# A change to a kernel

A Trainium2 kernel in raw Bass. Each change is traced through the code before it is run; then its result is given, and at the end why.

## The inputs

From the reference program:

~~~python
kernel_name = 'mk_audio_tower_d1_tok_audfeat256_r4_b17c08'
~~~

The reference program's inputs, by name, type and shape:

~~~text
x: float32 [32, 750, 64]
L0_tok_A_log: float32 [3, 64, 64]
L0_tok_D: float32 [3, 64]
L0_tok_W_dbc: float32 [3, 129, 64]
L0_tok_W_dt: float32 [3, 64, 1]
L0_tok_b_dt: float32 [3, 64]
L0_attn_Wqkv: float32 [192, 64]
L0_attn_bqkv: float32 [192]
L0_attn_Wproj: float32 [64, 64]
L0_attn_bproj: float32 [64]
L0_attn_temperature: float32 [1, 8, 1, 1]
L0_ffn_gate_w: float32 [64, 16]
L0_ffn_gate_b: float32 [16]
L0_ffn_w1: float32 [16, 64, 128]
L0_ffn_w2: float32 [16, 64, 128]
L0_ffn_w3: float32 [16, 128, 64]
~~~

## The kernel

This version passes the check below. Parts that the changes do not touch are left out, as marked.

~~~python
from contextlib import ExitStack
import concourse.bass as bass
from concourse import mybir
ALU = mybir.AluOpType
ACT = mybir.ActivationFunctionType
AXX = mybir.AxisListType.X
AXXY = mybir.AxisListType.XY
F32 = mybir.dt.float32
F32R = mybir.dt.float32r
BF16 = mybir.dt.bfloat16
I32 = mybir.dt.int32
BATCH, SEQ, C = 32, 750, 64
GROUPS, NB = 2, 8
NS = 64
# ... lines 15 to 19 left out
H, D = 8, 8
NT = 187
TP = 94
TOK = 2 * TP
QC = 2 * TOK
NQ = GROUPS * NB // 2
EARLY = [0]
QU = 8
QKVW = 216
SETUP_V = 2
NE, HID = 16, 128
CHUNKS = [(502 * i, min(502 * i + 502, 3008)) for i in range(6)]
CW = 502
QUAD = 288
FEATS = QUAD + 72
FT, FTN = 120, 3
NORM_EPS = 1e-12
PACK = [128, 128, 128, NS, H, LAYERS, LAYERS, LAYERS, LAYERS * 64, LAYERS * NS]
# ... lines 38 to 40 left out
PHASES = [(0, 0, 4), (0, 3000, 4), (0, 6000, 4), (0, 9000, 4), (1, 0, 4), (1, 3000, 4), (2, 0, 2), (2, 1496, 2)]
WIDTH = [750, 750, 748]
NP = len(PHASES)
UB = [sum(u for _, _, u in PHASES[:p]) for p in range(NP + 1)]
# ... lines 45 to 48 left out
def program(nc, a, out):
    SCALE = float(D) ** 0.25
    with ExitStack() as ctx:
        def sb(name, shape, dt=F32):
            return ctx.enter_context(nc.sbuf_tensor(name, shape, dt))
        def sem(name):
            return ctx.enter_context(nc.semaphore(name))
        pairs = [ctx.enter_context(nc.psum_tensor(f"pair{i}", [128, 1024], F32)) for i in range(4)]
        bank = [pairs[i // 2][:, 512 * (i % 2):512 * (i % 2) + 512] for i in range(8)]
        big = sb("big", [128, 24000])
        with nc.sbuf_tensor("x12", [128, 8992], F32) as x12, nc.sbuf_tensor("work", [128, 4400], F32) as work:
# ... lines 60 to 69 stand in the diff
        u = [big[:, 18000 + 3000 * i:21000 + 3000 * i] for i in range(2)]
        packed = sb("packed", [128, PACKED])
# ... lines 72 to 81 stand in the diff
        wZ = sb("wZ", [128, LAYERS, 128])
        w0pm = sb("w0pm", [128, LAYERS, 32])
        wdtr = sb("wdtr", [1, LAYERS, 128])
        AT = sb("AT", [64, LAYERS, 128])
# ... lines 86 to 97 left out
        w3 = sb("w3", [128, NE, 64])
# ... lines 99 to 112 left out
        def two(at, n, t=tmp):
            return [t[:, at + n * j:at + n * j + n] for j in range(2)]
# ... lines 115 to 119 left out
        def pick(at, rows, n, count=2):
            return [big[0:rows, at + n * j:at + n * j + n] for j in range(count)]
        qkv = [t.rearrange("p (u w) -> p u w", w=QKVW) for t in pick(0, TP, QU * QKVW)]
        qF, kF = ([t.rearrange("p (u f) -> p u f", f=FEATS) for t in pick(at, TP, QU * FEATS)] for at in (3456, 9216))
        kvm = [t.rearrange("p (k f c) -> p k f c", k=2, c=64) for t in pick(14976, FT, 4 * FTN * 64)]
        qT = [t.rearrange("p (f c) -> p f c", c=QC) for t in pick(16512, FT, FTN * QC)]
        attT = pick(18768, 128, QC)
        xn1, sq1T, sq2T = pick(19520, 128, QC, 3)
        sq = big[0:TP, 20648:20648 + QU * 128]
# ... lines 129 to 145 stand in the diff
        x_in = [sem(f"x_in{i}") for i in range(7)]
        z_p, mx_p, s_p, b_p, c_p = sem("z_p"), sem("mx_p"), sem("s_p"), sem("b_p"), sem("c_p")
        abs_a, relu_a, exp_a, log_a, one_a = sem("abs_a"), sem("relu_a"), sem("exp_a"), sem("log_a"), sem("one_a")
        dk_a, sel_a = sem("dk_a"), sem("sel_a")
# ... lines 150 to 156 left out
        cen2_p, var2_p, csq2_a, dev2_a, xn2_v = sem("cen2_p"), sem("var2_p"), sem("csq2_a"), sem("dev2_a"), sem("xn2_v")
# ... lines 158 to 162 left out
        kv_p, kv_v = sem("kv_p"), sem("kv_v")
        qt_p, qt_a = sem("qt_p"), sem("qt_a")
        at_p = sem("at_p")
        rec_a = sem("rec_a")
        att_v = sem("att_v")
        pr_p, pr_v = sem("pr_p"), sem("pr_v")
        gt_p, gt_v, gt_a = sem("gt_p"), sem("gt_v"), sem("gt_a")
# ... lines 170 to 184 stand in the diff
                      (gatew[blk, NE * k:NE * k + NE], a["gate_w"])]
        later += [(t[:, :], a[n]) for t, n in (
            (bqkv, "bqkv"), (bproj, "bproj"), (gateb, "gate_b"), (floor, "floor"), (ridx, "ridx"),
            (centering, "centering"), (averaging, "averaging"))]
        later += [(featw[:, :, :], a["featw"]), (w3[:, :, :], a["w3"])]
        PARAMS, LATER = 16 * len(first), 16 * len(later)
        X_PARTS = [(0, 750), (750, 1500), (1500, 2250), (2250, 3000), (3000, 6000), (6000, 9000), (9000, 12000)]
        DECV, DECP, DECA, DECG = 7, 7, 3, 7
# ... lines 193 to 200 stand in the diff
        def xcols(l, c, w):
            if l == 0:
                return big[:, c:c + w]
            return x12[:, 6000 * (l - 1) + c:6000 * (l - 1) + c + w]
# ... lines 205 to 234 left out
        def after(eng, sem, value):
            if value > 0:
                eng.wait_ge(sem, value)
# ... lines 238 to 247 left out
        def wait_alone(eng, sem, value):
            eng.wait_ge(sem, value)
            eng.sem_inc(waited, 1)
        block = ctx.enter_context(nc.Block())
        @block.sync
        def _(sp):
            def load(i):
                lo, hi = X_PARTS[i]
                g, at = divmod(lo, NB * SEQ)
                sp.dma_start(big[:, lo:hi], a["x"][:, g, at:at + hi - lo]).then_inc(x_in[i], 16)
            load(0)
            sp.wait_ge(params_in, PARAMS)
            for i in range(1, 7):
                load(i)
            sp.wait_ge(zeroed, 1)
            for dst, src in later:
                sp.dma_start(dst, src).then_inc(later_in, 16)
            sp.wait_ge(xa_g, STATIC * UNITS)
            sp.wait_ge(more_g, MG[NP])
# ... lines 267 to 278 stand in the diff
            pe.sem_inc(down_p, 2)
            pe.sem_inc(more_p, 1)
            def wide(dst, lhsT, rhs, w):
                pe.matmul(dst[:, 0:512], lhsT, rhs[:, 0:512], start=True, stop=True)
                return pe.matmul(dst[:, 512:w], lhsT, rhs[:, 512:w], start=True, stop=True)
# ... lines 284 to 325 left out
            def extreme_rows(p, pair):
# ... lines 327 to 330 left out
                for i in range(2 * U):
                    mm = pe.matmul(pairs[pair][32 * (i % 4):32 * (i % 4) + 32, 512 * (i // 4):512 * (i // 4) + w],
                                   w0pm[:, l, :], xcols(l, c + i * w, w), start=True, stop=True)
                mm.then_inc(dec_p, 1)
            def extremes_row(p, pair):
                pe.wait_ge(dec_v, p * DECV + 1)
                pe.matmul(pairs[pair][0:1, 0:128], smx[:, :], ident[:, :], start=True, stop=True).then_inc(dec_p, 1)
# ... lines 338 to 341 left out
            def bounds_transposed(p, pair):
                pe.wait_ge(dec_v, p * DECV + 3)
                pe.wait_ge(dec_g, p * DECG + 4)
                pe.transpose(pairs[pair][0:64, 256:384], amax2[:, :], ident[:, :]).then_inc(dec_p, 1)
            def ranks_and_quadratic(p, pair):
                l, dst = PHASES[p][0], pairs[pair]
# ... lines 348 to 350 left out
                pe.matmul(dst[0:1, 402:403], slow[:, :], ones64[:, :], start=True, stop=True).then_inc(dec_p, 1)
                pe.wait_ge(dec_g, p * DECG + 6)
                pe.matmul(dst[:, 512:640], wBTf[:, :], wCT[:, l, :], start=True, stop=True).then_inc(dec_p, 1)
            def picks(p, pair):
# ... lines 355 to 357 left out
                for i, t in enumerate((AT, wBT, wCT)):
                    mm = pe.matmul(pairs[pair][:, NS * i:NS * i + NS], t[:, l, :], onehot[:, :], start=True, stop=True)
                mm.then_inc(dec_p, 1)
            def more_slots(p):
                _, _, U = PHASES[p]
                last = UB[p + 1] - 1
                m = pe.value_load(count[0:1, p:p + 1], min_val=0, max_val=NS)
                with pe.If(m > STATIC):
                    pe.wait_ge(sc_v, STATIC * (last + 1))
                    pe.wait_ge(hc_v, STATIC * (last + 1))
                    pe.wait_ge(cor_v, min(last + 3, UNITS))
# ... lines 369 to 376 left out
                with pe.Else():
                    pe.sem_inc(more_p, 2 * MORE * U)
# ... lines 379 to 432 left out
            def attention():
# ... lines 434 to 440 left out
                def first_variance(r):
# ... lines 442 to 444 left out
                    pe.matmul(bank[1][:, 0:QC], averaging[:, :], sq1T, start=True, stop=True).then_inc(var1_p, 1)
                def second_center(r):
                    pe.wait_ge(pr_v, r + 1)
                    pe.wait_ge(xn1_v, min(r + 3, NQ))
                    after(pe, xn2_v, r)
                    center(r, bank[0], cen2_p)
                def second_variance(r):
                    pe.wait_ge(csq2_a, r + 1)
                    pe.wait_ge(pr_v, r + 1)
                    pe.matmul(bank[1][:, 0:QC], averaging[:, :], sq2T, start=True, stop=True).then_inc(var2_p, 1)
# ... lines 455 to 462 left out
                def moments(n):
# ... lines 464 to 470 left out
                    for b in range(2):
                        for f in range(FTN):
                            for p in range(2):
# ... lines 474 to 476 left out
                                mm = pe.matmul(bank[4 + n % 2][0:FT, at:at + 65],
                                               kF[r % 2][0:rows, unit, FT * f:FT * f + FT],
                                               qkv[r % 2][0:rows, unit, 143:208], start=(p == 0), stop=(p == 1))
                    mm.then_inc(kv_p, 1)
                def q_features(n):
# ... lines 482 to 487 left out
                    pe.wait_ge(qkv_v, 4 * min(r + 2, NQ))
                    for f in range(FTN):
                        t = FTN * n + f
                        after(pe, qt_a, t - 1)
                        for b in range(2):
                            for p in range(2):
                                at = TP * (2 * b + p)
                                mm = pe.transpose(bank[2 + t % 2][0:FT, at:at + TP],
                                                  qF[r % 2][:, (2 * (n % 2) + p) * 2 + b, FT * f:FT * f + FT],
                                                  ident[0:TP, 0:TP])
                        mm.then_inc(qt_p, 1)
                def attend(n):
                    pe.wait_ge(kv_v, n + 1)
                    pe.wait_ge(qt_a, FTN * n + FTN)
                    after(pe, att_v, n - 1)
                    dst = bank[5 if n % 2 else 6]
                    for k in range(2):
                        for f in range(FTN):
                            for b in range(2):
                                mm = pe.matmul(dst[64 * b:64 * b + 64, TOK * k:TOK * k + TOK],
                                               kvm[n % 2][:, k, FTN * b + f, :], qT[n % 2][:, f, TOK * b:TOK * b + TOK],
                                               start=(f == 0), stop=(f == FTN - 1))
                    mm.then_inc(at_p, 1)
                def project(r):
                    pe.wait_ge(att_v, 2 * r + 2)
                    pe.wait_ge(dev1_a, 2 * min(r + 3, NQ))
                    after(pe, dev2_a, 2 * r)
                    pe.matmul(bank[1][:, 0:QC], wproj[:, :], attT[r % 2], start=True, stop=True).then_inc(pr_p, 1)
                def gates(r):
                    pe.wait_ge(xn2_v, r + 1)
                    after(pe, dt_a, r - 1)
                    for t in range(4):
                        mm = pe.matmul(bank[7][0:TP, 2 * NE * t:2 * NE * t + 2 * NE],
                                       xs[:, QC * r + TP * t:QC * r + TP * t + TP], gatew[:, :], start=True, stop=True)
                    mm.then_inc(gt_p, 1)
                def dispatch_transposed(r):
                    pe.wait_ge(gt_v, r * GTN + GTN)
                    if r + 1 < NQ:
                        pe.wait_ge(gt_v, (r + 1) * GTN + 1)
# ... lines 527 to 540 stand in the diff
                    if att == 0:
                        project_qkv(qkvs, 2)
                        project_qkv(qkvs, 3)
                    if att is not None:
                        moments(2 * att)
                    if qkvs is not None and att != 0:
                        project_qkv(qkvs, 2)
                        project_qkv(qkvs, 3)
                    if ln2 is not None:
                        project(ln2)
                    if gate is not None:
                        gates(gate)
                    if att is not None:
# ... lines 554 to 561 stand in the diff
                        second_variance(ln2)
                    if att is not None:
                        attend(2 * att)
                    if ln1 is not None:
                        first_center(ln1)
                    if att is not None:
                        q_features(2 * att + 1)
                    if ln1 is not None:
                        first_variance(ln1)
                    if att is not None:
# ... lines 572 to 604 stand in the diff
            pe.wait_ge(params_in, PARAMS)
            for l in range(LAYERS):
                pe.matmul(bank[2][0:64, 128 * l:128 * l + 128].rearrange("p (k c) -> p k c", k=2), wtok[:, l, 1:65],
                          ident[0:64, 0:64].unsqueeze(1).to_broadcast([64, 2, 64]), start=True, stop=True)
                mm = pe.matmul(bank[3][0:64, 128 * l:128 * l + 128].rearrange("p (k c) -> p k c", k=2),
                               wtok[:, l, 65:129], ident[0:64, 0:64].unsqueeze(1).to_broadcast([64, 2, 64]),
                               start=True, stop=True)
            mm.then_inc(setup_p, 1)
            pe.wait_ge(setup_v, SETUP_V)
            for n in range(-2, UNITS):
                period(n)
            attention()
            experts()
# ... lines 618 to 624 stand in the diff
                z, d, e = pairs[0][:, 0:w], of(delta, n), E[:, 0:w]
                act.wait_ge(z_p, n + 1)
                after(act, dl_g, n)
                act.activation(e, z, ACT.Abs, bias=bdt[:, l:l + 1]).then_inc(abs_a, 1)
# ... lines 629 to 654 left out
            def spread_weights(p):
                act.wait_ge(dec_v, p * DECV + DECV)
                for j in range(STATIC):
                    for k in range(2):
                        at = NS * (k + 1) + j
                        ins = act.activation(sel[p % 2][j][k], blocks, ACT.Copy, scale=picked[p % 2][:, at:at + 1])
                ins.then_inc(sel_a, 1)
            def more_slots(p):
                l, _, U = PHASES[p]
                last = UB[p + 1] - 1
                m = act.value_load(count[0:1, p:p + 1], min_val=0, max_val=NS)
                with act.If(m > STATIC):
                    act.wait_ge(sc_v, STATIC * (last + 1))
                    with act.Fori(0, MORE) as i:
                        wait_alone(act, more_v, i * (3 * U) + MV[p])
                        for k in range(2):
                            ins = act.activation(gsel[k][:, :], blocks, ACT.Copy,
                                                 scale=picked[p % 2][:, bass.ds(i + (NS * (k + 1) + STATIC), 1)])
                        ins.then_inc(more_a, 1)
# ... lines 674 to 677 left out
                with act.Else():
                    act.sem_inc(more_a, MORE * (U + 1))
# ... lines 680 to 697 left out
            def attention():
                def first_squares(r):
                    act.wait_ge(cen1_p, r + 1)
                    after(act, var1_p, r)
                    act.activation(sq1T, bank[0][:, 0:QC], ACT.Square).then_inc(csq1_a, 1)
                def first_deviation(r):
                    act.wait_ge(var1_p, r + 1)
                    after(act, qkv_p, 4 * r)
                    act.activation(xn1, bank[1][:, 0:QC], ACT.Ln, bias=eps[:, :]).then_inc(dev1_a, 1)
                    act.wait_ge(dev1_a, 2 * r + 1)
                    act.activation(xn1, xn1, ACT.Exp, scale=-0.5).then_inc(dev1_a, 1)
                def second_squares(r):
                    act.wait_ge(cen2_p, r + 1)
                    after(act, var2_p, r)
                    act.activation(sq2T, bank[0][:, 0:QC], ACT.Square).then_inc(csq2_a, 1)
                def second_deviation(r):
                    dst = xs[:, QC * r:QC * r + QC]
                    act.wait_ge(var2_p, r + 1)
                    act.activation(dst, bank[1][:, 0:QC], ACT.Ln, bias=eps[:, :]).then_inc(dev2_a, 1)
                    act.wait_ge(dev2_a, 2 * r + 1)
                    act.activation(dst, dst, ACT.Exp, scale=-0.5).then_inc(dev2_a, 1)
# ... lines 719 to 724 left out
                def qk_norms(r):
                    act.wait_ge(nrm_v, r * NRV + 2)
                    act.activation(norm, norm, ACT.Ln).then_inc(nrm_a, 1)
                    act.wait_ge(nrm_a, r * NRA + 2)
                    act.activation(norm, norm, ACT.Exp, scale=-0.5).then_inc(nrm_a, 1)
                def k_linear(r):
                    act.wait_ge(nrm_v, r * NRV + 4)
                    act.wait_ge(ones_g, 1)
                    after(act, kv_p, 2 * (r - 1))
                    act.activation(kF[r % 2][:, :, QUAD:FEATS], qkv[r % 2][:, :, 72:144], ACT.Copy).then_inc(lin_a, 1)
                def q_linear(r):
                    act.wait_ge(nrm_v, r * NRV + 5)
                    after(act, qt_p, 2 * FTN * (r - 1))
                    act.activation(qF[r % 2][:, :, QUAD:FEATS], qkv[r % 2][:, :, 0:72], ACT.Copy).then_inc(lin_a, 1)
                def q_features(n):
                    after(act, at_p, n - 1)
                    for f in range(FTN):
                        t = FTN * n + f
                        act.wait_ge(qt_p, t + 1)
                        act.activation(qT[n % 2][:, f, :], bank[2 + t % 2][0:FT, 0:QC], ACT.Copy).then_inc(qt_a, 1)
                def reciprocal(n):
# ... lines 746 to 748 left out
                    dst = attT[r % 2][:, TOK * (n % 2):TOK * (n % 2) + TOK]
                    act.activation(dst, bank[5 if n % 2 else 6][:, TOK:2 * TOK], ACT.Ln).then_inc(rec_a, 1)
                    act.wait_ge(rec_a, 2 * n + 1)
                    act.activation(dst, dst, ACT.Exp, scale=-1.0).then_inc(rec_a, 1)
                def gate_exponentials(r):
                    act.wait_ge(gt_v, r * GTN + 3)
# ... lines 755 to 763 stand in the diff
                        gate_exponentials(gate)
                    if qkvs is not None:
                        qk_norms(qkvs)
                    if ln2 is not None:
# ... lines 768 to 775 stand in the diff
                        k_linear(qkvs)
                    if att is not None:
                        reciprocal(2 * att)
                    if qkvs is not None:
                        q_linear(qkvs)
                    if ln1 is not None:
                        first_squares(ln1)
                    if att is not None:
                        q_features(2 * att + 1)
                    if ln1 is not None:
                        first_deviation(ln1)
                    if att is not None:
                        reciprocal(2 * att + 1)
            def experts():
# ... lines 790 to 805 stand in the diff
            act.wait_ge(params_in, PARAMS)
            act.wait_ge(zeroed, 2)
            act.wait_ge(setup_v, 1)
            act.activation(A, A, ACT.Exp).then_inc(setup_a, 1)
# ... lines 810 to 812 left out
                period(n)
            attention()
            experts()
        @block.vector
# ... lines 817 to 823 stand in the diff
                v.wait_ge(blank_v, 1)
                v.wait_ge(params_in, PARAMS)
                v.tensor_scalar(A, A, 88.0, None, ALU.min)
                v.tensor_scalar(AT[:, :, :], AT[:, :, :], 88.0, None, ALU.min)
                for k in range(2):
                    blk = slice(64 * k, 64 * k + 64)
                    v.tensor_copy(w0pm[blk, :, k], w0[blk, :])
                    v.tensor_scalar(w0pm[blk, :, 2 + k], w0[blk, :], -1.0, None, ALU.mult)
                for l in range(LAYERS):
                    for k in range(2):
                        blk = slice(64 * k, 64 * k + 64)
                        ins = v.tensor_scalar(wZ[blk, l, blk], wdt[blk, l, :], w0[blk, l:l + 1], None, ALU.mult)
                ins.then_inc(setup_v, 1)
                for k in range(2):
# ... lines 838 to 844 stand in the diff
                v.tensor_copy(wCT[:, 2, :], bank[3][0:64, 256:384])
                v.wait_ge(setup_a, 2)
                v.tensor_scalar(A, A, -1.0, None, ALU.mult)
                v.tensor_scalar(AT[:, :, :], AT[:, :, :], -1.0, None, ALU.mult).then_inc(setup_v, 1)
                v.wait_ge(zeroed, 2)
            def bc(t, m):
                return t.unsqueeze(len(t.shape)).to_broadcast(list(t.shape) + [m])
            def over(t, m, at):
# ... lines 853 to 862 stand in the diff
                v.wait_ge(dec_p, p * DECP + 1)
                if U == 4:
                    src = pairs[pair][:, :].rearrange("p (b t) -> p b t", b=2)[:, :, 0:w]
# ... lines 866 to 879 left out
            def ranked_and_quadratic(p, pair):
# ... lines 881 to 885 left out
                v.tensor_tensor(mT2[p % 2][:, :], src[:, 512:640], blocks, ALU.mult).then_inc(dec_v, 1)
# ... lines 887 to 895 left out
            def product(n):
# ... lines 897 to 899 left out
                v.tensor_tensor(PT[:, 0:w], pairs[3][:, 0:w], x, ALU.mult).then_inc(p_v, 1)
            def by_delta(n):
# ... lines 902 to 904 left out
                v.tensor_tensor(pairs[3][:, 0:w], pairs[3][:, 0:w], of(delta, n), ALU.mult).then_inc(t_v, 1)
            def output(n):
                _, l, w, x = unit(n)
                v.wait_ge(t_v, n + 1)
                if l < 2:
                    after(v, yp_g, n)
                    dst, t = y0T[:, 0:w], pairs[3][:, 0:w]
                else:
                    dst, t, x = pooled(n), seqs(pairs[3], l), seqs(x, l)
                v.scalar_tensor_tensor(dst, t, dskip[:, l:l + 1], x, ALU.add, ALU.mult).then_inc(y_v, 1)
            def load(n, j):
# ... lines 916 to 919 left out
                v.tensor_tensor(bu, bu, of(u, n), ALU.mult).then_inc(bu_v, 1)
# ... lines 921 to 930 left out
            def read(n, j):
# ... lines 932 to 935 left out
                v.tensor_tensor(h, h, pairs[2][:, 0:w], ALU.mult).then_inc(hc_v, 1)
            def more_slots(p):
                l, _, U = PHASES[p]
                w = WIDTH[l]
                last = UB[p + 1] - 1
                m = v.value_load(count[0:1, p:p + 1], min_val=0, max_val=NS)
                with v.If(m > STATIC):
                    v.wait_ge(xa_g, STATIC * (last + 1))
                    with v.Fori(0, MORE) as i:
                        for q in range(U):
# ... lines 946 to 948 left out
                            v.tensor_tensor(bu, bu, of(u, UB[p] + q), ALU.mult).then_inc(more_v, 1)
# ... lines 950 to 952 left out
                            v.tensor_tensor_scan(h, dA[1][:, 0:w], bu, 0.0, ALU.mult, ALU.add).then_inc(more_v, 1)
                            wait_alone(v, more_p, i * (2 * U) + (MP[p] + 2 * q + 2))
                            wait_alone(v, more_v, at + (MV[p] + 3 * q + 2))
                            v.tensor_tensor(h, h, pairs[2][:, 0:w], ALU.mult).then_inc(more_v, 1)
                with v.Else():
                    v.sem_inc(more_v, 3 * MORE * U)
# ... lines 959 to 1002 left out
            def attention():
                def first_normalized(r):
                    v.wait_ge(dev1_a, 2 * r + 2)
                    v.tensor_tensor(xn1, bank[0][:, 0:QC], xn1, ALU.mult).then_inc(xn1_v, 1)
                def second_normalized(r):
                    dst = xs[:, QC * r:QC * r + QC]
                    v.wait_ge(dev2_a, 2 * r + 2)
                    v.tensor_tensor(dst, bank[0][:, 0:QC], dst, ALU.mult).then_inc(xn2_v, 1)
                def qkv_bias(r, i):
# ... lines 1012 to 1017 left out
                    dst = qkv[r % 2][:, 2 * i:2 * i + 2, :].rearrange("p b (k c) -> p b k c", c=72)[:, :, :, 0:64]
# ... lines 1019 to 1021 left out
                def norm_step(r, i, ins):
                    ins.then_inc(nrm_v, 1)
                    v.wait_ge(nrm_v, r * NRV + i)
                def qk_sums(r):
                    v.wait_ge(nrm_a, r * NRA + 1)
# ... lines 1027 to 1031 left out
                def qk_scale(r):
                    v.wait_ge(nrm_a, r * NRA + 3)
# ... lines 1034 to 1039 left out
                def moments(n):
                    v.wait_ge(kv_p, n + 1)
# ... lines 1042 to 1044 left out
                    v.tensor_tensor(kvm[n % 2][:, 1], src[:, :, 0:1].to_broadcast([FT, 2 * FTN, 64]), featw[:, :, :],
                                    ALU.mult).then_inc(kv_v, 1)
                def attend(n):
                    r = n // 2
                    v.wait_ge(rec_a, 2 * n + 2)
                    dst = attT[r % 2][:, TOK * (n % 2):TOK * (n % 2) + TOK]
                    v.tensor_tensor(dst, bank[5 if n % 2 else 6][:, 0:TOK], dst, ALU.mult).then_inc(att_v, 1)
                def residual(r):
                    v.wait_ge(pr_p, r + 1)
                    x = resid[:, QC * r:QC * r + QC]
                    v.scalar_tensor_tensor(x, bank[1][:, 0:QC], bproj[:, :], x, ALU.add, ALU.add).then_inc(pr_v, 1)
                def gating(r):
                    step = [0]
                    def then(ins):
                        step[0] += 1
# ... lines 1060 to 1066 stand in the diff
                    def logits():
                        v.wait_ge(gt_p, r + 1)
                        after(v, gt_v, r * GTN)
                        then(v.tensor_tensor(lg, bank[7][0:TP, 0:QU * NE].rearrange("p (u e) -> p u e", e=NE),
                                             over(gateb[0:TP, :], QU, 1), ALU.add))
                        then(v.tensor_reduce(m1, lg, AXX, ALU.max))
                        then(v.tensor_tensor(lg, lg, bc(m1, NE), ALU.subtract))
                    def first_mask():
                        then(v.scalar_tensor_tensor(eq, lg, 0.0, over(ridx[0:TP, :], QU, 1), ALU.is_equal, ALU.mult))
                        first_of(mask)
                        then(v.scalar_tensor_tensor(rest, mask, BIG_NEG, lg, ALU.mult, ALU.add))
                    def second_mask():
                        then(v.tensor_reduce(m2, rest, AXX, ALU.max))
                        then(v.tensor_tensor(eq, rest, bc(m2, NE), ALU.is_equal))
                        then(v.tensor_tensor(eq, eq, over(ridx[0:TP, :], QU, 1), ALU.mult))
                        first_of(mask2)
                    def weights():
                        v.wait_ge(gt_a, r + 1)
                        then(v.tensor_tensor(mask, mask, mask2, ALU.add))
# ... lines 1086 to 1107 stand in the diff
                        qkv_bias(qkvs, 0)
                        qkv_bias(qkvs, 1)
                    if att == 0:
                        qkv_bias(qkvs, 2)
                        qkv_bias(qkvs, 3)
                    if att is not None:
                        moments(2 * att)
# ... lines 1115 to 1129 left out
                    if ln2 is not None:
                        second_normalized(ln2)
                    if gate is not None:
                        second_mask()
                    if att is not None:
                        attend(2 * att)
                    if gate is not None:
# ... lines 1137 to 1168 stand in the diff
            attention()
            experts()
# ... lines 1171 to 1177 stand in the diff
                pool.wait_ge(log_a, n + 1)
                pool.wait_ge(relu_a, n + 1)
                pool.tensor_tensor(d, d, R[:, 0:w], ALU.add).then_inc(sum_g, 1)
            def corrected(n):
# ... lines 1182 to 1185 left out
                pool.tensor_tensor(d, d, E[:, 0:w], ALU.add).then_inc(dl_g, 1)
            def inputs(n):
                _, _, _, x = unit(n)
                pool.wait_ge(dl_g, n + 1)
                pool.tensor_tensor(of(u, n), of(delta, n), x, ALU.mult).then_inc(u_g, 1)
            def pool_output(n):
                _, l, _, _ = unit(n)
                pool.wait_ge(y_v, n + 1)
                if l < 2:
                    even, odd = halves(y0T, l)
                    pool.tensor_tensor(pooled(n), even, odd, ALU.add).then_inc(yp_g, 1)
            def add(n, j):
# ... lines 1198 to 1201 left out
                if l < 2:
                    even, odd = halves(hT[j], l)
                    pool.wait_ge(xa_g, STATIC * n + j) if n or j else None
                    pool.tensor_tensor(parts(pT, l), even, odd, ALU.add).then_inc(hf_g, 1)
                    pool.wait_ge(yp_g, n + 1)
                    pool.wait_ge(hf_g, STATIC * n + j + 1)
                    pool.tensor_tensor(pooled(n), pooled(n), parts(pT, l), ALU.add).then_inc(xa_g, 1)
                else:
                    pool.wait_ge(xa_g, STATIC * n + j)
                    pool.tensor_tensor(pooled(n), pooled(n), seqs(hT[j], l), ALU.add).then_inc(xa_g, 1)
            def bounds(p):
                l = PHASES[p][0]
                pool.wait_ge(dec_v, p * DECV + 3)
                pool.tensor_scalar(zb[:, :], nz[:, :], -1.0, bdt[:, l:l + 1], ALU.mult, ALU.add).then_inc(dec_g, 1)
# ... lines 1216 to 1219 left out
                pool.tensor_scalar(dmin[:, :], dL[:, :], de[:, :], rz[:, :], ALU.min, ALU.add).then_inc(dec_g, 1)
                pool.wait_ge(dec_g, p * DECG + 3)
                pool.tensor_scalar(amax2[:, :], A[:, l, :], dmin[:, :], None, ALU.mult).then_inc(dec_g, 1)
            def classes(p):
# ... lines 1224 to 1228 left out
                pool.tensor_scalar(wBTf[:, :], wBT[:, l, :], fast[:, :], None, ALU.mult).then_inc(dec_g, 1)
# ... lines 1230 to 1233 left out
            def more_slots(p):
                l, _, U = PHASES[p]
                last = UB[p + 1] - 1
                m = pool.value_load(count[0:1, p:p + 1], min_val=0, max_val=NS)
                with pool.If(m > STATIC):
                    pool.wait_ge(xa_g, STATIC * (last + 1))
                    with pool.Fori(0, MORE) as i:
                        for q in range(U):
# ... lines 1242 to 1244 left out
                            if l < 2:
                                even, odd = halves(hT[1], l)
                                pool.tensor_tensor(parts(pT, l), even, odd, ALU.add).then_inc(more_g, 1)
                                wait_alone(pool, more_g, i * (2 * U) + (MG[p] + 2 * q + 1))
                                pool.tensor_tensor(x, x, parts(pT, l), ALU.add).then_inc(more_g, 1)
                            else:
                                pool.tensor_tensor(x, x, seqs(hT[1], l), ALU.add).then_inc(more_g, 2)
                with pool.Else():
                    pool.sem_inc(more_g, 2 * MORE * U)
# ... lines 1254 to 1281 left out
            def attention():
                pool.wait_ge(xa_g, STATIC * UNITS)
                pool.wait_ge(more_g, MG[NP])
                for t in qkv:
                    pool.memset(t[:, :, 64:72], 1.0)
                    ins = pool.memset(t[:, :, 136:144], 1.0)
                ins.then_inc(ones_g, 1)
                for r in range(NQ):
                    def heads(at):
                        return qkv[r % 2][:, :, at:at + 64].rearrange("p u (h d) -> p u h d", d=D)
                    pool.wait_ge(nrm_v, r * NRV + 4)
                    after(pool, kv_p, 2 * (r - 1))
                    products(pool, kF[r % 2], heads(72)).then_inc(kf_g, 1)
                    if r not in EARLY:
                        pool.wait_ge(nrm_v, r * NRV + 5)
                        after(pool, qt_p, 2 * FTN * (r - 1))
# ... lines 1298 to 1309 stand in the diff
            pool.memset(ones64[:, :], 1.0)
            pool.memset(eps[:, :], LN_EPS)
            pool.memset(zero[:, :], 0.0)
            pool.memset(fscale[:, 8:16], SCALE)
            pool.memset(resid[:, :], 0.0).then_inc(zeroed, 1)
# ... lines 1315 to 1320 left out
def products(eng, dst, t):
    at = 0
    for k in range(D):
        m = D - k
        ins = eng.tensor_tensor(dst[:, :, at:at + H * m].rearrange("p u (h d) -> p u h d", d=m),
# ... lines 1326 to 1328 left out
def shape_constants():
# ... lines 1330 to 1346 left out
    dsel = np.zeros((2, 3, NE, 2 * NE), f)
# ... lines 1348 to 1400 left out
~~~

## The check

Each version is built for the chip and then run in the instruction-level simulator with its race detector on. The run must end, and the outputs must be finite and agree with the reference within bounds. A version can fail by a data race, a semaphore race, a deadlock, NaN or inf, wrong values, a read of memory that it has not written, or a refusal by the build. The simulator fills memory that was never written with NaN and refuses most reads of bytes that still belong to an earlier tile.

## Change 1, to the kernel above

~~~diff
--- before.py
+++ after.py
@@ -60,10 +60,8 @@
             pass
         w1 = sb("w1", [128, NE * HID])
         w2 = sb("w2", [128, NE * HID])
-        dsel = sb("dsel", [96, NE, 128], BF16)
         xs = sb("xs", [128, 2 * NB * TOK])
-        d3T = sb("d3T", [96, 2 * NB * TOK], BF16)
-        hidden = sb("hidden", [128, 3760])
+        hidden = sb("hidden", [128, 6288])
         resid = sb("resid", [128, 2 * NB * TOK])
         tmp = sb("tmp", [128, 3256])
         delta = [big[:, 12000 + 3000 * i:15000 + 3000 * i] for i in range(2)]
@@ -72,10 +70,8 @@
         ident, blocks, tri, slotno, temp, w0, bdt, dskip, wdt, A = (
             packed[:, at:at + n] for at, n in zip(PACK_AT, PACK))
         wdt, A = (t.rearrange("p (l n) -> p l n", l=LAYERS) for t in (wdt, A))
-        identb = sb("identb", [128, 128], BF16)
         ridx = sb("ridx", [128, NE])
         featw = sb("featw", [FT, 2 * FTN, 64])
-        dselr = sb("dselr", [96, 2 * NE])
         wtok = sb("wtok", [64, LAYERS, 129])
         wBT = sb("wBT", [64, LAYERS, 128])
         wCT = sb("wCT", [64, LAYERS, 128])
@@ -129,17 +125,18 @@
         norm = big[0:TP, 21672:21672 + QU * 16].rearrange("p (u h) -> p u h", h=16)
         lg, eq, mask, rest, mask2, ex = (t.rearrange("p (u e) -> p u e", e=NE) for t in pick(21800, TP, QU * NE, 6))
         small = big[0:TP, 22568:22600].rearrange("p (k u) -> p k u", u=QU)
-        d3 = [t.bitcast(BF16).rearrange("p (u e) -> p u e", u=QU) for t in pick(22600, TP, QU * 24)]
-        dispatchT = bank[7].bitcast(BF16)[0:96, 256:256 + QC]
+        dispatch = [t.rearrange("p (u e) -> p u e", e=NE) for t in pick(22600, TP, QU * NE)]
+        dispatchT = bank[7][0:2 * NE, 128:128 + QC]
         sT = two(0, CW)
-        wT = two(2 * CW, CW)
-        mT = pick(16000, 128, CW)
         hidT = two(0, CW, hidden) + two(2 * CW, CW, hidden)
+        xw = two(4 * CW, CW, hidden) + two(6 * CW, CW, hidden)
+        dT = two(8 * CW, QC, hidden)
+        wx = big[:, 0:NE * CW].rearrange("p (e c) -> p e c", e=NE)
+        dispatched = nc.dram_tensor("dispatched", (2, NE, 2 * NB * TOK), F32, kind="Internal").ap()
         waited = sem("waited")
         params_in = sem("params_in")
         later_in = sem("later_in")
         staged = sem("staged")
-        dsel_v = sem("dsel_v")
         zeroed = sem("zeroed")
         blank_v = sem("blank_v")
         setup_v, setup_a, setup_p = sem("setup_v"), sem("setup_a"), sem("setup_p")
@@ -170,15 +167,13 @@
         dt_p, dt_a = sem("dt_p"), sem("dt_a")
         h1_p, h2_p = sem("h1_p"), sem("h2_p")
         silu_a = sem("silu_a")
-        dw_p = sem("dw_p")
-        dw_a = sem("dw_a")
+        dw_d, wx_d, xw_g = sem("dw_d"), sem("wx_d"), sem("xw_g")
         hid_v = sem("hid_v")
         down_p = sem("down_p")
-        mix_v = sem("mix_v")
-        add_g = sem("add_g")
+        add_v = sem("add_v")
         out_d = sem("out_d")
         first = [(packed[:, :], a["packed"]), (wtok[:, :, :], a["w_tok"]), (AT[:, :, :], a["alogT"])]
-        later = [(dselr[:, :], a["dsel"])]
+        later = []
         for k in range(2):
             blk = slice(64 * k, 64 * k + 64)
             later += [(wqkv[blk, 192 * k:192 * k + 192], a["wqkv"]), (wproj[blk, blk], a["wproj"]),
@@ -193,8 +188,9 @@
         SLOT_UNITS = [MORE * n for n in UB]
         MP, MV, MG = ([1 + k * n for n in SLOT_UNITS] for k in (2, 3, 2))
         MA = [1 + MORE * (UB[p] + p) for p in range(NP + 1)]
-        NRV, NRA, GTN = 5, 3, 22
+        NRV, NRA, GTN = 5, 3, 17
         FF = NE * 2
+        SHARE = 4
         PERIODS = NQ + 5
         def stages(t):
             return [t - i if 0 <= t - i < NQ else None for i in range(6)]
@@ -267,12 +263,38 @@
             for dst, name in ((w1, "w1"), (w2, "w2")):
                 for k in range(2):
                     sp.dma_start(dst[64 * k:64 * k + 64, :], a[name]).then_inc(staged, 16)
-            for r in range(NQ):
+            def keep(r):
+                sp.wait_ge(dt_a, r + 1)
+                sp.dma_start(dispatched[:, :, QC * r:QC * r + QC].rearrange("b e c -> (b e) c"), dT[r % 2][0:2 * NE, :])\
+                    .then_inc(dw_d, 16)
+            def spread(j):
+                lo, hi = CHUNKS[j]
+                sp.wait_ge(dw_d, 16 * (-(-hi // QC)))
+                for e in range(0, NE, SHARE):
+                    if j == 0:
+                        sp.wait_ge(qt_p, 2 * FTN * NQ)
+                        sp.wait_ge(kv_p, 2 * NQ)
+                    else:
+                        sp.wait_ge(xw_g, NE * (j - 1) + e + SHARE)
+                    for b in range(2):
+                        sp.dma_start(wx[64 * b:64 * b + 64, e:e + SHARE, 0:hi - lo],
+                                     dispatched[b:b + 1, e:e + SHARE, lo:hi].to_broadcast([64, SHARE, hi - lo]))\
+                            .then_inc(wx_d, 16)
+            def store(r):
                 chunk = next(c for c, (_, hi) in enumerate(CHUNKS) if hi >= QC * r + QC)
-                sp.wait_ge(add_g, (chunk + 1) * NE + 2)
+                sp.wait_ge(add_v, chunk + 1)
                 sp.dma_start(out[:, 2 * r:2 * r + 2, :],
                              resid[:, r * QC:(r + 1) * QC].rearrange("p (b t) -> p b t", b=2)[:, :, 0:NT]
                              ).then_inc(out_d, 16)
+            for r in range(NQ - 2):
+                keep(r)
+            spread(0)
+            for r in range(NQ - 2, NQ):
+                keep(r)
+            for j in range(1, len(CHUNKS)):
+                spread(j)
+            for r in range(NQ):
+                store(r)
             sp.wait_ge(out_d, 16 * NQ)
         @block.tensor
         def _(pe):
@@ -527,14 +549,14 @@
                     after(pe, dt_a, r)
                     for t in range(4):
                         mm = pe.transpose(dispatchT[:, TP * t:TP * t + TP],
-                                          d3[r % 2][:, 2 * t:2 * t + 2, :].rearrange("p b e -> p (b e)"),
-                                          identb[0:TP, 0:TP])
+                                          dispatch[r % 2][:, 2 * t:2 * t + 2, :].rearrange("p b e -> p (b e)"),
+                                          ident[0:TP, 0:TP])
                     mm.then_inc(dt_p, 1)
                 pe.wait_ge(later_in, LATER)
                 pe.wait_ge(xa_g, STATIC * UNITS)
                 pe.wait_ge(more_g, MG[NP])
                 for t in range(PERIODS):
-                    ln1, qkvs, att, ln2, gate, dispatch = stages(t)
+                    ln1, qkvs, att, ln2, gate, last = stages(t)
                     if qkvs is not None:
                         project_qkv(qkvs, 0)
                         project_qkv(qkvs, 1)
@@ -554,8 +576,8 @@
                         moments(2 * att + 1)
                     if ln2 is not None:
                         second_center(ln2)
-                    if dispatch is not None:
-                        dispatch_transposed(dispatch)
+                    if last is not None:
+                        dispatch_transposed(last)
                     if att is not None:
                         q_features(2 * att)
                     if ln2 is not None:
@@ -572,33 +594,31 @@
                         attend(2 * att + 1)
             def experts():
                 pe.wait_ge(staged, 64)
-                pe.wait_ge(dsel_v, 1)
                 pe.wait_ge(dt_a, NQ)
                 for j, (lo, hi) in enumerate(CHUNKS):
                     w = hi - lo
                     step0 = j * FF
                     expert0 = j * NE
-                    dj = d3T[:, lo:hi]
-                    def up(weights, e, b, dst, signal):
+                    def up(weights, e, b, x, dst, signal):
                         blk = slice(64 * b, 64 * b + 64)
-                        pe.matmul(dst, weights[blk, HID * e:HID * e + HID], xs[blk, lo:hi], start=True, stop=True)\
+                        pe.matmul(dst, weights[blk, HID * e:HID * e + HID], x[blk, :], start=True, stop=True)\
                             .then_inc(signal, 1)
                     def down(e):
                         pe.wait_ge(hid_v, step0 + 2 * e + 4)
-                        pe.wait_ge(mix_v, expert0 + e + 1)
+                        if e == 0:
+                            after(pe, add_v, j - 1)
                         for b in range(2):
-                            mm = pe.matmul(bank[4 + e % 2][64 * b:64 * b + 64, 0:w], w3[:, e, :],
-                                           hidT[(2 * e + b) % 4][:, 0:w], start=True, stop=True)
+                            mm = pe.matmul(bank[4 + j % 2][64 * b:64 * b + 64, 0:w], w3[:, e, :],
+                                           hidT[(2 * e + b) % 4][:, 0:w], start=(e == 0), stop=(e == NE - 1))
                         mm.then_inc(down_p, 1)
                     for e in range(NE):
                         pe.wait_ge(silu_a, step0 + 2 * e + 2)
                         for b in range(2):
-                            up(w1, e, b, bank[b][:, 0:w], h1_p)
-                        pe.wait_ge(dw_a, expert0 + e + 1)
-                        pe.matmul(bank[6 + e % 2][:, 0:w], dsel[:, e, :], dj, start=True, stop=True).then_inc(dw_p, 1)
+                            up(w1, e, b, xs[:, lo:hi], bank[b][:, 0:w], h1_p)
+                        pe.wait_ge(xw_g, expert0 + e + 1)
                         pe.wait_ge(hid_v, step0 + 2 * e + 2)
                         for b in range(2):
-                            up(w2, e, b, bank[2 + b][:, 0:w], h2_p)
+                            up(w2, e, b, xw[e % 4][:, 0:w], bank[2 + b][:, 0:w], h2_p)
                         if e:
                             down(e - 1)
                     down(NE - 1)
@@ -618,7 +638,6 @@
         @block.scalar
         def _(act):
             act.sem_inc(silu_a, 2)
-            act.sem_inc(dw_a, 2)
             act.sem_inc(more_a, 1)
             def softplus(n):
                 _, l, w, _ = unit(n)
@@ -755,9 +774,10 @@
                     act.activation(ex, lg, ACT.Exp).then_inc(gt_a, 1)
                 def dispatch_transposed(r):
                     act.wait_ge(dt_p, r + 1)
-                    act.activation(d3T[:, QC * r:QC * r + QC], dispatchT, ACT.Copy).then_inc(dt_a, 1)
+                    after(act, dw_d, 16 * (r - 1))
+                    act.activation(dT[r % 2][0:2 * NE, :], dispatchT, ACT.Copy).then_inc(dt_a, 1)
                 for t in range(PERIODS):
-                    ln1, qkvs, att, ln2, gate, dispatch = stages(t)
+                    ln1, qkvs, att, ln2, gate, last = stages(t)
                     if qkvs is not None:
                         qk_squares(qkvs)
                     if gate is not None:
@@ -768,8 +788,8 @@
                         second_squares(ln2)
                     if att is not None:
                         q_features(2 * att)
-                    if dispatch is not None:
-                        dispatch_transposed(dispatch)
+                    if last is not None:
+                        dispatch_transposed(last)
                     if ln2 is not None:
                         second_deviation(ln2)
                     if qkvs is not None:
@@ -790,16 +810,10 @@
                 act.preload_act_table(ACT.Silu)
                 for j, (lo, hi) in enumerate(CHUNKS):
                     w = hi - lo
-                    step0 = j * FF
                     for i in range(FF):
-                        act.wait_ge(h1_p, step0 + i + 1)
-                        act.wait_ge(hid_v, step0 + i + 1)
+                        act.wait_ge(h1_p, j * FF + i + 1)
+                        act.wait_ge(hid_v, j * FF + i + 1)
                         act.activation(sT[i % 2][:, 0:w], bank[i % 2][:, 0:w], ACT.Silu).then_inc(silu_a, 1)
-                        if i % 2:
-                            e = i // 2
-                            act.wait_ge(dw_p, j * NE + e + 1)
-                            act.wait_ge(mix_v, j * NE + e + 1)
-                            act.activation(wT[e % 2][:, 0:w], bank[6 + e % 2][:, 0:w], ACT.Copy).then_inc(dw_a, 1)
             for dst, src in first:
                 act.dma_start(dst, src).then_inc(params_in, 16)
             act.preload_act_table_set("natural_log_exp_and_others")
@@ -817,7 +831,6 @@
         def _(v):
             v.sem_inc(more_v, 1)
             v.sem_inc(hid_v, 2)
-            v.sem_inc(mix_v, 2)
             def setup():
                 v.memset(w0pm[:, :, :], 0.0)
                 v.memset(wZ[:, :, :], 0.0).then_inc(blank_v, 1)
@@ -838,7 +851,6 @@
                     v.tensor_copy(wdtr[:, :, 64 * k:64 * k + 64], wdt[0:1, :, :])
                 v.tensor_scalar(dskip[:, 0:2], dskip[:, 0:2], 0.5, None, ALU.mult)
                 v.tensor_scalar(fscale[:, 0:8], temp, SCALE, None, ALU.mult)
-                v.tensor_copy(identb[:, :], ident[:, :])
                 v.wait_ge(setup_p, 1)
                 v.tensor_copy(wBT[:, :, :].rearrange("p l c -> p (l c)"), bank[2][0:64, 0:384])
                 v.tensor_scalar(wCT[:, 0:2, :].rearrange("p l c -> p (l c)"), bank[3][0:64, 0:256], 0.5, None, ALU.mult)
@@ -853,10 +865,6 @@
                 shape = list(t.shape)
                 shape.insert(at, m)
                 return t.unsqueeze(at).to_broadcast(shape)
-            def select_weights():
-                for b in range(2):
-                    ins = v.tensor_copy(dsel[:, :, 64 * b:64 * b + 64], bc(dselr[:, NE * b:NE * b + NE], 64))
-                ins.then_inc(dsel_v, 1)
             def extremes(p, pair):
                 l, _, U = PHASES[p]
                 w = WIDTH[l] // 2
@@ -1060,7 +1068,6 @@
                         ins.then_inc(gt_v, 1)
                         v.wait_ge(gt_v, r * GTN + step[0])
                     m1, first, m2, den = (small[:, k, :] for k in range(4))
-                    d = d3[r % 2]
                     def first_of(dst):
                         then(v.tensor_reduce(first, eq, AXX, ALU.max))
                         then(v.tensor_tensor(dst, eq, bc(first, NE), ALU.is_equal))
@@ -1086,22 +1093,15 @@
                         then(v.tensor_tensor(lg, ex, mask, ALU.mult))
                         then(v.tensor_reduce(den, lg, AXX, ALU.add))
                         then(v.reciprocal(den, den))
-                        then(v.tensor_tensor(lg, lg, bc(den, NE), ALU.mult))
-                    def split():
                         after(v, dt_p, r - 1)
-                        then(v.tensor_copy(d[:, :, 0:16], lg))
-                        then(v.tensor_tensor(lg, lg, d[:, :, 0:16], ALU.subtract))
-                        then(v.tensor_copy(d[:, :, 16:32], lg))
-                        then(v.tensor_tensor(lg, lg, d[:, :, 16:32], ALU.subtract))
-                        v.tensor_copy(d[:, :, 32:48], lg).then_inc(gt_v, 1)
+                        v.tensor_tensor(dispatch[r % 2], lg, bc(den, NE), ALU.mult).then_inc(gt_v, 1)
                         assert step[0] == GTN - 1
-                    return logits, first_mask, second_mask, weights, split
+                    return logits, first_mask, second_mask, weights
                 v.wait_ge(later_in, LATER)
-                select_weights()
                 for t in range(PERIODS):
                     ln1, qkvs, att, ln2, gate, _ = stages(t)
                     if gate is not None:
-                        logits, first_mask, second_mask, weights, split = gating(gate)
+                        logits, first_mask, second_mask, weights = gating(gate)
                     if ln2 is not None:
                         attend(2 * ln2 + 1)
                     if qkvs is not None:
@@ -1137,32 +1137,19 @@
                         weights()
                     if ln1 is not None:
                         first_normalized(ln1)
-                    if gate is not None:
-                        split()
                     if qkvs in EARLY:
                         q_products(qkvs)
             def experts():
                 for j, (lo, hi) in enumerate(CHUNKS):
                     w = hi - lo
-                    step0 = j * FF
-                    expert0 = j * NE
-                    def mix(e):
-                        v.wait_ge(down_p, expert0 + e + 3)
-                        v.wait_ge(dw_a, expert0 + e + 3)
-                        v.wait_ge(add_g, expert0 + e + 1)
-                        v.tensor_tensor(mT[e % 2][:, 0:w], bank[4 + e % 2][:, 0:w], wT[e % 2][:, 0:w], ALU.mult)\
-                            .then_inc(mix_v, 1)
-                    for e in range(NE):
-                        for b in range(2):
-                            i = 2 * e + b
-                            v.wait_ge(silu_a, step0 + i + 3)
-                            v.wait_ge(h2_p, step0 + i + 1)
-                            v.wait_ge(down_p, expert0 + e + 1)
-                            v.tensor_tensor(hidT[i % 4][:, 0:w], bank[2 + b][:, 0:w], sT[b][:, 0:w], ALU.mult)\
-                                .then_inc(hid_v, 1)
-                        if e:
-                            mix(e - 1)
-                    mix(NE - 1)
+                    for i in range(FF):
+                        v.wait_ge(silu_a, j * FF + i + 3)
+                        v.wait_ge(h2_p, j * FF + i + 1)
+                        v.wait_ge(down_p, j * NE + i // 2 + 1)
+                        v.tensor_tensor(hidT[i % 4][:, 0:w], bank[2 + i % 2][:, 0:w], sT[i % 2][:, 0:w], ALU.mult)\
+                            .then_inc(hid_v, 1)
+                    v.wait_ge(down_p, j * NE + NE + 2)
+                    v.tensor_tensor(resid[:, lo:hi], resid[:, lo:hi], bank[4 + j % 2][:, 0:w], ALU.add).then_inc(add_v, 1)
             setup()
             for n in range(-2, UNITS):
                 period(n)
@@ -1171,7 +1158,6 @@
         @block.gpsimd
         def _(pool):
             pool.sem_inc(more_g, 1)
-            pool.sem_inc(add_g, 2)
             def summed(n):
                 _, _, w, _ = unit(n)
                 d = of(delta, n)
@@ -1298,12 +1284,12 @@
                         products(pool, qF[r % 2], heads(0)).then_inc(qf_g, 1)
             def experts():
                 for j, (lo, hi) in enumerate(CHUNKS):
-                    expert0 = j * NE
                     for e in range(NE):
-                        pool.wait_ge(add_g, expert0 + e + 2)
-                        pool.wait_ge(mix_v, expert0 + e + 3)
-                        r = resid[:, lo:hi]
-                        pool.tensor_tensor(r, r, mT[e % 2][:, 0:hi - lo], ALU.add).then_inc(add_g, 1)
+                        pool.wait_ge(xn2_v, -(-hi // QC))
+                        pool.wait_ge(wx_d, 32 * (j * NE + e) // SHARE // 32 * 32 + 32)
+                        after(pool, h2_p, 2 * (j * NE + e - 3))
+                        pool.tensor_tensor(xw[e % 4][:, 0:hi - lo], xs[:, lo:hi], wx[:, e, 0:hi - lo], ALU.mult)\
+                            .then_inc(xw_g, 1)
             pool.memset(wqkv[:, :], 0.0)
             pool.memset(gatew[:, :], 0.0)
             pool.memset(wproj[:, :], 0.0).then_inc(zeroed, 1)
~~~

### Trace

1. The diff in order:
 - Buffers: `dsel`, `d3T`, `identb` and `dselr` go. `hidden` grows from 3760 to 6288 columns.
 - Views: `dispatch` is fp32, `dispatchT` is bank 7 rows 0:32, columns 128:504. `xw` has 4 slots and `dT` 2 in `hidden`. `wx` is `big[:, 0:8032]`. `dispatched` is in DRAM.
 - Semaphores: `dw_d`, `wx_d`, `xw_g` and `add_v` come in. `dw_p`, `dw_a`, `mix_v`, `add_g` and `dsel_v` go. GTN goes from 22 to 17.
 - SP: `keep`, `spread`, `store`.
 - PE: fp32 transposes. `up` takes its moving operand as an argument, and `down` accumulates in bank 4 + j%2.
 - ACT: copies into `dT`, and the wT copy goes.
 - DVE: `split` and `mix` go, and one add to `resid` per chunk comes in.
 - Pool: computes `xw` from `xs` and `wx`.

2. Space. Removed per partition: 4096 + 6016 + 256 + 128 = 10496 bytes. Added: 2528*4 = 10112. The tensors after the `x12`/`work` block formerly summed to 4096 + 1024 + 3008 + 1504 + 3760 = 13392 words, which equals 8992 + 4400. They now sum to 4096 + 3008 + 6288 = 13392, so `resid` still starts past `work`. Inside `hidden`, `dT` ends at 4016 + 752 = 4768, under 6288. `dispatch` ends at 22856, under 24000.

3. Does GTN = 17 match? `logits` has 3 steps, `first_mask` 1+2+1 = 4, `second_mask` 3+2 = 5, and `weights` has add, mult, reduce and reciprocal = 4. That gives 16, as `assert step[0] == GTN - 1` wants, and the last multiply makes 17. PE waits `gt_v` for `r*GTN + GTN`. Overwriting `dispatch[r%2]` needs transpose r-2 done, and `after(v, dt_p, r - 1)` gives it.

4. Bank 7: `gates` writes columns 0:128 and `dispatchT` starts at 128. PE waits `gt_v >= (r+1)*GTN+1`, so DVE has read the next logits before the transposes. `after(pe, dt_a, r)` keeps the ACT read of the earlier result ahead. Input [94, 32] with `ident[0:TP, 0:TP]` gives [32, 94], all fp32.

5. Does `wx` overwrite live attention data? Columns 0:8032 cover `qkv` (0:3456) and part of `qF`. `spread(0)` waits `qt_p >= 48` and `kv_p >= 16`. These are the last q transposes and moments (NQ = 8, FTN = 3), which themselves follow the products and linear copies of the last r. Later chunks wait `xw_g >= 16*(j-1)+e+4`, which follows the Pool reads of the four experts replaced. No live reader remains.

6. Can `spread(0)` before keep(6) deadlock? Attention for r = 7 runs in period 9 and dispatch r runs in period r+5. The ACT copy for r = 7 needs `dw_d >= 96`, which is keeps 0 to 5, all issued before `spread(0)`. Period 9 needs nothing later from SP. The order drains.

7. Experts on PE. For j = 0, `down(0)` starts both 64-row halves of bank 4; they lie in different quadrants, so one clear does not touch the other half. e = 1..15 accumulate. For j = 2, `after(pe, add_v, 1)` covers the DVE read of chunk 0. DVE waits `down_p >= 16j+18`, with 2 preset, so all 16 downs are complete. `hidT` slots are released by `down_p >= 16j + i//2 + 1`. An `xw` overwrite at n = 4 waits `h2_p >= 2`, both matmuls of n = 0; at n = 95 it waits 184, the end of n = 91. All counts agree.

8. What can meet the new DMA waits? `keep(r)` adds 16 to the single `dw_d`. keep(0) is issued after `dt_a >= 1`. ACT's copy for r = 1 calls `after(act, dw_d, 0)`, which waits for nothing, so keep(1) is issued after `dt_a >= 2` with keep(0) possibly in flight. The copy for r = 2 into `dT[0]` waits `dw_d >= 16`. The increments may come 8 from keep(0) and 8 from keep(1). The Trainium skill, "DMA: Bandwidth & Descriptors", says a DMA's engines finish independently, completion is not FIFO per issuing engine, and two DMAs in flight on one semaphore can fill each other's count. Nothing printed makes keep(1) follow keep(0)'s completion.

9. Middle and last trips repeat this. For r = 5, ACT waits 64 with keep(4) possibly issued beside keep(3), a possible total of 80. For r = 7 it waits 96, while SP may still sit in `spread(0)`; six keeps total exactly 96 if keep(6) is not yet issued. `spread(0)` waits `dw_d >= 32` after six keeps were issued; keep(5) may be unfinished, though ACT's own waits bound how far the earlier ones lag. `spread(1)` needs 48.

10. `wx_d` is the sharper case. `spread(0)` issues 4 groups of 2 DMAs, and once `qt_p` and `kv_p` are met nothing separates them: 8 DMAs, total 128. Pool's expression evaluates left to right as (n//4)*32+32. For n = 0 it waits `wx_d >= 32`, n = 4 waits 64, and n = 12 waits 128. The first wait should mean both halves of experts 0:4 have landed, yet any mixture of the 8 DMAs supplies 32. Pool would then read `wx[:, 0]` with one half missing. For j = 1, e = 0, `xw_g >= 4` follows only that same weak wait. No line closes this.

11. The parts untouched show the contrast. `x_in` has one semaphore for each of seven loads, while `params_in`, `later_in`, `staged` and `out_d` are waited only at their full totals. Partial counts over concurrent DMAs are new here.

12. Remaining: the `store` waits use `add_v >= chunk+1`. Pool's `xs` read waits `xn2_v >= ceil(hi/376)`. The broadcast DMA source [64, 4, w] has a zero step on the source side only, which is legal. `b e c -> (b e) c` merges evenly into 32 rows.

13. Weighing: space, counts, banks and progress hold. The waits on `dw_d` at partial totals, and then on `wx_d` at 32, 64 and 96 with eight DMAs outstanding, can be met by different increments. `dw_d >= 16` in dispatch r = 2 is met first. The expected failure is a semaphore race, with the related data race on `dT` or `wx` its consequence. The remaining doubt is whether the simulator treats same-queue DMAs as ordered.

Verdict before the run: it fails with a semaphore race (chance of passing: 24 in 100).

### Result

The version failed with a semaphore race.

~~~text
SemaphoreRace: Activation (I-5284) waits for semaphore $185 dw_d >= 16, which can be met by SP (I-83) (incremented it to 16) and also by SP (I-85) (incremented it to 32): on hardware the wait may pass after either.
~~~

## Trying a fix

Step 8 names this fault: Activation's `dw_d >= 16`, before reusing `dT[0]`, can be met by SP's I-83 (to 16) or I-85 (to 32), the first two keeps. Step 10 names the same slip in `wx_d`. One semaphore per reused slot or expert group serves.

~~~diff
--- before.py
+++ after.py
@@ -168,5 +168,7 @@
         h1_p, h2_p = sem("h1_p"), sem("h2_p")
         silu_a = sem("silu_a")
-        dw_d, wx_d, xw_g = sem("dw_d"), sem("wx_d"), sem("xw_g")
+        dw_d = [sem(f"dw_d{i}") for i in range(2)]
+        wx_d = [sem(f"wx_d{i}") for i in range(4)]
+        xw_g = sem("xw_g")
         hid_v = sem("hid_v")
         down_p = sem("down_p")
@@ -267,8 +269,10 @@
                 sp.wait_ge(dt_a, r + 1)
                 sp.dma_start(dispatched[:, :, QC * r:QC * r + QC].rearrange("b e c -> (b e) c"), dT[r % 2][0:2 * NE, :])\
-                    .then_inc(dw_d, 16)
+                    .then_inc(dw_d[r % 2], 16)
             def spread(j):
                 lo, hi = CHUNKS[j]
-                sp.wait_ge(dw_d, 16 * (-(-hi // QC)))
+                kept = -(-hi // QC)
+                for k in range(2):
+                    sp.wait_ge(dw_d[k], 16 * ((kept + 1 - k) // 2))
                 for e in range(0, NE, SHARE):
                     if j == 0:
@@ -280,5 +284,5 @@
                         sp.dma_start(wx[64 * b:64 * b + 64, e:e + SHARE, 0:hi - lo],
                                      dispatched[b:b + 1, e:e + SHARE, lo:hi].to_broadcast([64, SHARE, hi - lo]))\
-                            .then_inc(wx_d, 16)
+                            .then_inc(wx_d[e // SHARE], 16)
             def store(r):
                 chunk = next(c for c, (_, hi) in enumerate(CHUNKS) if hi >= QC * r + QC)
@@ -775,5 +779,5 @@
                 def dispatch_transposed(r):
                     act.wait_ge(dt_p, r + 1)
-                    after(act, dw_d, 16 * (r - 1))
+                    after(act, dw_d[r % 2], 16 * (r // 2))
                     act.activation(dT[r % 2][0:2 * NE, :], dispatchT, ACT.Copy).then_inc(dt_a, 1)
                 for t in range(PERIODS):
@@ -1287,5 +1291,5 @@
                     for e in range(NE):
                         pool.wait_ge(xn2_v, -(-hi // QC))
-                        pool.wait_ge(wx_d, 32 * (j * NE + e) // SHARE // 32 * 32 + 32)
+                        pool.wait_ge(wx_d[e // SHARE], 32 * j + 32)
                         after(pool, h2_p, 2 * (j * NE + e - 3))
                         pool.tensor_tensor(xw[e % 4][:, 0:hi - lo], xs[:, lo:hi], wx[:, e, 0:hi - lo], ALU.mult)\
~~~

Each `dw_d[r % 2]` increment now follows ACT's wait for that slot's earlier keeps. Each `wx_d` group counts two DMAs per chunk, and its next pair follows Pool's wait through `xw_g`. Three to eight required keeps split correctly by parity, as do the first two. Six semaphores replace two, with no SBUF change. The remaining risk is a race in reusing `big` or `hidden`, hidden by the first failure; the printed waits make it unlikely. Chance of passing: 83 in 100.

The patched version passed the check.

The pass confirms that both splits together clear the check and that no further fault hidden by the first one showed; neither was run alone, and the patched version was not run on a chip. It cures the fault: the keeps of one slot now follow one another on their own semaphore, while keeps of different slots may still overlap. It takes four more semaphores.

## Why change 1 failed

The deciding rule is in the Trainium skill's "DMA: Bandwidth & Descriptors" page: a DMA's engines finish independently, so DMAs in flight on one semaphore can fill each other's count. Before the change, ACT copied each round into its own columns of `d3T`, with no DMA and no slot to reuse. A chip could be harmed too (not run): ACT may overwrite `dT[0]` while keep(0) still reads it.

The trace in hindsight. The forecast was right, by the right cause. Step 8 decided it, naming the very wait that was reported. The result settles step 13's doubt: the simulator does not take DMAs on one SP queue as ordered for this wait. Step 10's second fault was not reached by the first run, so no run showed it alone. The patched version does not have it: each `wx_d[e // SHARE]` gets two DMAs per chunk and is waited at `32 * j + 32`, their full total so far, and the next chunk's pair is issued only after `xw_g` counts that follow that wait.

To carry over. When a wait takes a partial total of a semaphore that several DMAs raise, whether to reuse a slot or to read what has landed, check whether a DMA that the wait does not count can be issued before that wait passes; if it can, and nothing orders it after the completion of the DMAs that the wait counts, its increments can meet the wait.
